# A change to a kernel

A Trainium2 kernel in raw Bass. Each change is traced through the code before it is run; then its result is given, and at the end why.

## The inputs

From the reference program:

~~~python
kernel_name = 'mk_seq_preln_d2_jaxref_r8_461a20'
~~~

The reference program's inputs, by name, type and shape:

~~~text
L0_attn_resid_pre: float32 [2, 1024, 256]
L0_attn_Wq: float32 [2048, 256]
L0_attn_Wk: float32 [2048, 256]
L0_attn_Wv: float32 [2048, 256]
L0_attn_Wo: float32 [256, 2048]
L0_ffn_w_gate_up: float32 [2048, 256]
L0_ffn_w_proj: float32 [256, 1024]
L1_attn_in_proj_weight: float32 [1024, 256]
L1_attn_conv1d_weight: float32 [512, 4]
L1_attn_x_proj_weight: float32 [160, 512]
L1_attn_dt_proj_weight: float32 [512, 128]
L1_attn_dt_proj_bias: float32 [512]
L1_attn_A_log: float32 [512, 16]
L1_attn_D: float32 [512]
L1_attn_out_proj_weight: float32 [256, 512]
L1_ffn_w_gate: float32 [256, 1024]
L1_ffn_w_up: float32 [256, 1024]
L1_ffn_w_down: float32 [1024, 256]
~~~

## The kernel

This version passes the check below. Parts that the changes do not touch are left out, as marked.

~~~python
import math
from contextlib import ExitStack
import numpy as np
import concourse.bass as bass
from concourse import mybir
F32 = mybir.dt.float32
F32R = mybir.dt.float32r
BF16 = mybir.dt.bfloat16
ACT = mybir.ActivationFunctionType
ALU = mybir.AluOpType
AX_X = mybir.AxisListType.X
P = 128
BANK = 512
B, S, D = 2, 1024, 256
KD = D // P
TILES = S // P
H, DH = 16, 128
PAIRS = H // 2
F = 4 * D
KF = F // P
GROUP = 64
DI, DN, DR, DC = 512, 16, 128, 4
DT = DI // P
RING = 4
HALF_UNITS = DN * 2
# ... lines 26 to 31 left out
def program(nc, x_in, slopes_in, wqk_in, wv_in, wo_in, wgu0_in, wp0_in, win_in, wx_in, wdt_in,
            wout_in, vec_in, alog_in, wgu1_in, wdn1_in, out):
    ctx = ExitStack()
    with ctx:
        def sem(name):
            return ctx.enter_context(nc.semaphore(name))
        def dram(name, shape, dt):
            return nc.dram_tensor(name, shape, dt).ap()
        def place(stack, name, shape, dt=F32):
            return stack.enter_context(nc.sbuf_tensor(name, shape, dt))
        x = place(ctx, "x", [P, B * TILES, D])
        ident = place(ctx, "ident", [P, P])
        ident_bf = place(ctx, "ident_bf", [P, P], BF16)
        half_neg = place(ctx, "half_neg", [P, TILES])
# ... lines 46 to 51 stand in the diff
        conv_w = vecs[:, 0:DT * DC]
        dt_bias = vecs[:, DT * DC:DT * (DC + 1)]
        skip_d = vecs[:, DT * (DC + 1):DT * (DC + 2)]
        ps = ctx.enter_context(nc.psum_tensor("ps", [P, 8, BANK], F32))
        bc_dram = dram("bc_dram", (B * 2 * DN, S), F32)
        NQ = KD * 2 * F + KF * D
        NG = NQ // GROUP
        NGU = KD * 2 * F
        mem = ExitStack()
# ... lines 61 to 67 left out
        mem = ExitStack()
# ... lines 69 to 71 left out
        mem = ExitStack()
        a_xh = place(mem, "a_xh", [P, KD, S], F32R)
        a_xl = place(mem, "a_xl", [P, KD, S], F32R)
# ... lines 75 to 84 left out
        bias = place(mem, "bias", [P, 2, S])
# ... lines 86 to 93 left out
        a_xn = prob[:, 0:TILES * D].rearrange("p (t d) -> p t d", d=D)
        def causal_row(qt):
            return qt * (qt + 1) // 2 * P, (qt + 1) * P
        late = ExitStack()
        win_hi = place(late, "win_hi", [P, KD, 2 * DI], F32R)
        win_lo = place(late, "win_lo", [P, KD, 2 * DI], F32R)
        wx_hi = place(late, "wx_hi", [P, DT, DR + 2 * DN], F32R)
        wx_lo = place(late, "wx_lo", [P, DT, DR + 2 * DN], F32R)
        wdt_hi = place(late, "wdt_hi", [P, DI], F32R)
# ... lines 103 to 109 stand in the diff
        dn_hi = place(mem, "dn_hi", [P, KF, D], F32R)
        dn_lo = place(mem, "dn_lo", [P, KF, D], F32R)
        f_xn = place(mem, "f_xn", [P, 2, D])
        f_xh = place(mem, "f_xh", [P, 2, D], F32R)
# ... lines 114 to 132 left out
        mem = ExitStack()
        m_delta = place(mem, "m_delta", [P, DT, S])
        uy_mem = ExitStack()
        m_u = place(uy_mem, "m_u", [P, DT, S])
        m_y = place(uy_mem, "m_y", [P, DT, S])
        uy_mem.close()
# ... lines 139 to 169 stand in the diff
        ends = {e: sem(f"{e}_phases") for e in ("sp", "pe", "act", "dve", "pool")}
        seen = sem("seen")
# ... lines 172 to 175 left out
        n_stat, n_mv, n_eps, n_rstd, n_xn, n_tp, n_hi, n_lo = (sem(n) for n in (
# ... lines 177 to 183 left out
        (fw_in, fw_hi, fw_lo, f_stat, f_mv, f_eps, f_rstd, f_xn_s, f_xt, f_xt_hi, f_xt_lo, f_gu, f_silu, f_hd,
         f_ss, f_ssp, f_inv_s, f_absd, f_step, f_sp, f_ht, f_ht_hi, f_ht_lo, f_dn, f_res, out_s) = (
            sem(n) for n in (
# ... lines 187 to 198 stand in the diff
                "scan_done", "hc_done", "y_added", "y_skip", "yz_done", "y_hi", "y_lo", "m_o_full", "m_o_added"))
        c_in = (c_in0, c_in1, c_in2, c_in3)
        block = ctx.enter_context(nc.Block())
        def phase_end(eng, me, number):
            eng.drain().then_inc(ends[me], 1)
            for other in ends:
                if other != me:
                    eng.wait_ge(ends[other], number)
        def passes(exact_weights=False):
            return ((0, 0), (1, 0)) if exact_weights else ((0, 0), (0, 1), (1, 0))
        def s_bank(n):
            return 2 * (n % 2)
        def unit(b, half, it, v, e):
# ... lines 212 to 219 stand in the diff
                sp.dma_start(x[:, b * TILES:(b + 1) * TILES, :],
                             x_in[b].rearrange("(t p) d -> p t d", p=P)).then_inc(x_in_s[b], 16)
            sp.dma_start(slopes[:, :], slopes_in).then_inc(const_in, 16)
            sp.dma_start(negA[:, :], alog_in).then_inc(const_in, 16)
# ... lines 224 to 246 left out
            sp.dma_start(q_raw[:, 0:NGU], wgu0_in).then_inc(q_in, 16)
            sp.dma_start(q_raw[:, NGU:NQ], wp0_in).then_inc(q_in, 16)
            sp.wait_ge(q_in, 32)
            phase_end(sp, "sp", PH_O1)
            at = 0
            for src, cols in ((win_in, KD * 2 * DI), (wx_in, DT * (DR + 2 * DN)), (wdt_in, DI), (wout_in, DT * D)):
                sp.dma_start(raw[:, at:at + cols], src).then_inc(mw_in, 16)
# ... lines 254 to 267 stand in the diff
                            sp.wait_ge(y_added, unit(b, half, it, v, 0) + 2)
                            sp.sem_inc(seen, 1)
                            sp.dma_start(m_C[:, v, :], bc_dram[bass.ds(it * RING + (v + 2 * DN * b + DN), 1), :]
# ... lines 271 to 278 stand in the diff
                sp.sem_inc(seen, 1)
# ... lines 280 to 292 stand in the diff
            return p * 20 + 8
        def use_of(k, last=False):
            if last:
# ... lines 296 to 299 left out
        def pe_qk(pe, p, m, count):
# ... lines 301 to 304 left out
            for c in range(2):
                bank = ps[:, s_bank(m) + c, :]
                seq = [(a, w, k) for a, w in passes() for k in range(KD)]
# ... lines 308 to 449 left out
        def pe_ffn(pe, kind, n_bodies):
# ... lines 451 to 512 left out
            body(final, end=True)
# ... lines 514 to 544 stand in the diff
                    pe.wait_ge(m_xd_read, 4 * (b + 1))
                for c in range(2):
                    if e == 0:
                        pe.wait_ge(m_xd_lo, 2 * b + c + 1)
                    for i, (a, w) in enumerate(passes()):
                        mm = nc.tensor.matmul(ps[:, (4 + 2 * e + c) % 8, :], (wdt_hi, wdt_lo)[w][:, e * P:(e + 1) * P],
# ... lines 551 to 566 stand in the diff
                        mm = nc.tensor.transpose(ps[:, 4 * half + t // 2, (t % 2) * 2 * P + e * P:
# ... lines 568 to 573 stand in the diff
                pe.wait_ge(scan_done, n + 3)
                for t in range(TILES):
                    if e == 0:
                        pe.wait_ge(ub_done, n * (TILES // 2) + (t + 1))
                    mm = nc.tensor.transpose(ps[:, 4 + 2 * e + t // 4, (t % 4) * P:(t % 4 + 1) * P],
                                             m_uB[:, v % 2, t, e * P:(e + 1) * P], ident[:, :])
                mm.then_inc(db_done, 1)
            def add_state(half, it, v, e, begin=False, end=False):
                pe.wait_ge(hc_done, unit(b, half, it, v, e) + 1)
                for c in range(2):
                    mm = nc.tensor.matmul(ps[:, 2 * e + c, :], ident[:, :],
                                          m_h[:, 2 * (v % 2) + e, c * BANK:(c + 1) * BANK],
                                          start=begin, stop=end)
                mm.then_inc(y_added, 1)
            last = DN // RING - 1
            for half in range(2):
                for e in range(2):
                    expand(half, 0, 0, e)
                    if half:
                        add_state(0, last, RING - 1, e, end=True)
                if half:
                    pe.wait_ge(y_skip, DT * b + 2)
                for v in range(1, RING):
                    for e in range(2):
                        expand(half, 0, v, e)
                        add_state(half, 0, v - 1, e, begin=(v == 1))
                with pe.Fori(1, last + 1) as it:
                    for v in range(RING):
                        for e in range(2):
                            expand(half, it, v, e)
                            if v:
                                add_state(half, it, v - 1, e)
                            else:
# ... lines 607 to 621 stand in the diff
            pe_attention(pe, 0)
            pe_attention(pe, 1)
            phase_end(pe, "pe", PH_A)
            pe_out(pe, 1, (0, 1, 2, 3))
            pe_quant(pe)
# ... lines 627 to 647 stand in the diff
            flat4, flat3 = "p a b c -> p (a b c)", "p a b -> p (a b)"
            def split_qk(p):
                act.wait_ge(w_in, p * 32 + 32)
                nc.scalar.activation(wqk_hi[:, :, :, :].rearrange(flat4), wqk_raw[:, :, :, :].rearrange(flat4),
                                     ACT.Copy).then_inc(w_hi_s, 1)
            def split_v(p):
                nc.scalar.activation(wv_hi[:, :, :].rearrange(flat3), wv_raw[:, :, :].rearrange(flat3),
                                     ACT.Copy).then_inc(w_hi_s, 1)
# ... lines 656 to 717 left out
        def act_ffn_weights(act, hi, cols):
            act.wait_ge(fw_in, 32)
            nc.scalar.activation(hi[:, :, :].rearrange("p k n -> p (k n)"), raw[:, cols], ACT.Copy).then_inc(fw_hi, 1)
# ... lines 721 to 766 left out
        def mamba_weights():
            flat3 = "p k n -> p (k n)"
            parts, at = [], 0
            for hi, lo, cols in ((win_hi, win_lo, KD * 2 * DI), (wx_hi, wx_lo, DT * (DR + 2 * DN)),
# ... lines 771 to 773 left out
                at += cols
            return parts
        def act_mamba_weights(act):
# ... lines 777 to 821 stand in the diff
            act.wait_ge(ut_full, 2 * b + 1)
            for c in range(2):
# ... lines 824 to 850 stand in the diff
            nc.scalar.activation(q_sgn[:, :], q_bf[:, :], ACT.Sign).then_inc(q_act, 1)
            gu, dn = (t[:, :, :].rearrange("p k n -> p (k n)") for t in (gu_hi, dn_hi))
            for n in range(12):
                act.wait_ge(q_tp, n + 1)
                nc.scalar.activation(gu[:, n * BANK:(n + 1) * BANK] if n < 8 else dn[:, (n - 8) * BANK:(n - 7) * BANK],
                                     ps[:, n % 4, :].bitcast(BF16)[:, 0:BANK], ACT.Copy).then_inc(q_ev, 1)
        @block.scalar
        def _(act):
# ... lines 859 to 861 left out
            nc.scalar.activation(negA[:, :], negA[:, :], ACT.Exp).then_inc(a_exp, 1)
            act_attention(act, 0)
            act_attention(act, 1)
            phase_end(act, "act", PH_A)
            act_quant(act)
# ... lines 867 to 883 stand in the diff
                dve.wait_ge(n_stat, TILES * n + t + 1)
                nc.vector.bn_aggr(mv[:, t, :], stats[:, t, :]).then_inc(n_mv, 1)
            dve.wait_ge(n_rstd, n + 1)
# ... lines 887 to 898 stand in the diff
                if not isinstance(p, int) or p != first:
                    dve.wait_ge(masked, (p - 1) * 16 + (8 * u + 8))
                nc.vector.tensor_scalar(bias[:, u, :], ramp[:, :], slopes[:, bass.ds((p - first) * 2 + u, 1)],
                                        None, ALU.mult).then_inc(bias_ready, 1)
            def qk(p, m):
                dve.wait_ge(hi_done, p * 4 + (m + 1))
                src = ps[:, s_bank(m):s_bank(m) + 2, :].rearrange("p a n -> p (a n)")
# ... lines 906 to 911 left out
            def scores(p, k, use):
                at, n = causal_row(k % 8)
# ... lines 914 to 927 left out
            def four(p, k0, use0, halfway=None):
                for i in range(4):
                    if i == 2 and halfway:
                        halfway()
                    scores(p, k0 + i, use0 + i)
                    if i:
                        recip(p, k0 + i - 1)
                recip(p, k0 + 3)
            def body(p, last):
# ... lines 937 to 944 left out
                if not last:
# ... lines 946 to 948 left out
                    four(p + 1, 0, B0 + NEXT_SCORES)
# ... lines 950 to 956 stand in the diff
            head_bias(first, 0)
# ... lines 958 to 964 left out
        def dve_attention_residual(dve, b):
            for i in range(TILES // 2):
                dve.wait_ge(o_full, TILES // 2 * b + i + 1)
# ... lines 968 to 977 stand in the diff
                for j in range(2):
                    row = x[:, bass.ds((p - first) * 2 + j, 1), :].rearrange("p o d -> p (o d)")
# ... lines 980 to 1077 left out
            residual(final, 1)
        def dve_mamba_weights(dve):
# ... lines 1080 to 1106 stand in the diff
            dve.wait_ge(m_xd_full, 4 * (b + 1))
            k = 0
            def did(ins):
                nonlocal k
                ins.then_inc(m_sp, 1)
                k += 1
                dve.wait_ge(m_sp, 5 * DT * b + k)
# ... lines 1114 to 1127 left out
        def dve_mamba_scan(dve, b):
            def state(half, it, v):
                for e in range(2):
                    n = unit(b, half, it, v, e)
                    dve.wait_ge(da_done, n + 1)
                    dve.wait_ge(y_added, n + 5)
                    dve.wait_ge(db_done, n + 5)
                    nc.vector.tensor_tensor_scan(m_h[:, 2 * (v % 2) + e, :], m_da[:, 2 * (v % 2) + e, :], drive(e),
                                                 0.0, ALU.mult, ALU.add).then_inc(scan_done, 1)
            with dve.Fori(0, DN // RING) as it:
                for v in range(RING):
# ... lines 1139 to 1166 stand in the diff
                return t[:, :].rearrange(G3, e=GROUP)
# ... lines 1168 to 1191 left out
        def _(dve):
# ... lines 1193 to 1195 left out
            dve.sem_inc(scan_done, 4)
# ... lines 1197 to 1200 left out
            phase_end(dve, "dve", PH_A)
            dve_quant(dve)
            dve_attention_residual(dve, 1)
# ... lines 1204 to 1218 stand in the diff
            nc.gpsimd.tensor_scalar(rstd[:, :], mv[:, :, 1], LN_EPS, None, ALU.add).then_inc(n_eps, 1)
            pool.wait_ge(n_eps, n + 1)
            nc.gpsimd.tensor_tensor(rstd[:, :], rstd[:, :], half_neg[:, :], ALU.pow).then_inc(n_rstd, 1)
        def pool_attention(pool, b):
# ... lines 1223 to 1235 left out
            def norm(p, k):
                at, n = causal_row(k % 8)
# ... lines 1238 to 1259 left out
        def pool_ffn_weights(pool, n, lo, hi, cols):
            pool.wait_ge(fw_hi, n + 1)
            nc.gpsimd.tensor_tensor(lo[:, :, :].rearrange("p k n -> p (k n)"), raw[:, cols],
                                    hi[:, :, :].bitcast(F32).rearrange("p k n -> p (k n)"),
                                    ALU.subtract).then_inc(fw_lo, 1)
# ... lines 1265 to 1301 left out
        def _(pool):
# ... lines 1303 to 1316 left out
            nc.gpsimd.affine_select(out=ramp[:, :], in_=ramp[:, :], compare_op=ALU.is_ge, fill=MASKED,
                                    base=S - P, pattern=[[-1, S]], channel_multiplier=1).then_inc(pool_const, 1)
            pool_attention(pool, 0)
            pool_attention(pool, 1)
            phase_end(pool, "pool", PH_A)
# ... lines 1322 to 1336 stand in the diff
    return [start * start ** i for i in range(n)]
def kernel(L0_attn_resid_pre, L0_attn_Wq, L0_attn_Wk, L0_attn_Wv, L0_attn_Wo, L0_ffn_w_gate_up, L0_ffn_w_proj,
# ... lines 1339 to 1343 left out
    def rows(w):
# ... lines 1345 to 1378 left out
~~~

## The check

Each version is built for the chip and then run in the instruction-level simulator with its race detector on. The run must end, and the outputs must be finite and agree with the reference within bounds. A version can fail by a data race, a semaphore race, a deadlock, NaN or inf, wrong values, a read of memory that it has not written, or a refusal by the build. The simulator fills memory that was never written with NaN and refuses most reads of bytes that still belong to an earlier tile.

## Change 1, to the kernel above

~~~diff
--- before.py
+++ after.py
@@ -46,6 +46,7 @@
         stats = place(ctx, "stats", [P, TILES, 6])
         mv = place(ctx, "mv", [P, TILES, 2])
         rstd = place(ctx, "rstd", [P, TILES])
+        act_scratch = place(ctx, "act_scratch", [P, 1])
         slopes = place(ctx, "slopes", [P, H])
         negA = place(ctx, "negA", [P, DN * DT])
         vecs = place(ctx, "vecs", [P, DT * (DC + 2)])
@@ -103,7 +104,12 @@
         wdt_lo = place(late, "wdt_lo", [P, DI], F32R)
         wout_hi = place(late, "wout_hi", [P, DT, D], F32R)
         wout_lo = place(late, "wout_lo", [P, DT, D], F32R)
-        raw = place(late, "raw", [P, NQ])
+        raw_mem = ExitStack()
+        raw = place(raw_mem, "raw", [P, NQ])
+        raw_mem.close()
+        m_xh1 = place(late, "m_xh1", [P, KD, S], F32R)
+        m_xl1 = place(late, "m_xl1", [P, KD, S], F32R)
+        raw_rest = place(late, "raw_rest", [P, NQ - 2 * KD * S])
         mem = ExitStack()
         gu_hi = place(mem, "gu_hi", [P, KD, 2 * F], F32R)
         gu_lo = place(mem, "gu_lo", [P, KD, 2 * F], F32R)
@@ -139,31 +145,35 @@
         xc_hi = place(mem, "xc_hi", [P, DT, S], F32R)
         xc_lo = place(mem, "xc_lo", [P, DT, S], F32R)
         m_xc = place(mem, "m_xc", [P, DT, S])
-        m_z = place(mem, "m_z", [P, DT, S])
-        m_uT = place(mem, "m_uT", [P, 2, TILES, 2 * P])
+        z_mem = ExitStack()
+        m_z = place(z_mem, "m_z", [P, DT, S])
+        z_mem.close()
+        m_yh = place(mem, "m_yh", [P, DT, S], F32R)
+        t_mem = ExitStack()
+        m_uT = place(t_mem, "m_uT", [P, 2, TILES, 2 * P])
+        t_mem.close()
+        m_yl = place(mem, "m_yl", [P, DT, S], F32R)
         m_bT = place(mem, "m_bT", [P, TILES, 2 * DN])
-        log_mem = ExitStack()
-        m_e = place(log_mem, "m_e", [P, DT, S])
-        m_l = place(log_mem, "m_l", [P, DT, S])
-        log_mem.close()
         pre = ExitStack()
-        m_xh = place(pre, "m_xh", [P, KD, S], F32R)
-        m_xl = place(pre, "m_xl", [P, KD, S], F32R)
-        m_xp = place(pre, "m_xp", [P, 2, DC - 1 + S])
-        m_dl_h = place(pre, "m_dl_h", [P, S], F32R)
-        m_dl_l = place(pre, "m_dl_l", [P, S], F32R)
-        m_bc = place(pre, "m_bc", [2 * DN, S])
+        m_xh0 = place(pre, "m_xh0", [P, KD, S], F32R)
+        m_xl0 = place(pre, "m_xl0", [P, KD, S], F32R)
+        low_mem = ExitStack()
+        m_xp = place(low_mem, "m_xp", [P, 2, DC - 1 + S])
+        m_dl_h = place(low_mem, "m_dl_h", [P, S], F32R)
+        m_dl_l = place(low_mem, "m_dl_l", [P, S], F32R)
+        m_bc = place(low_mem, "m_bc", [2 * DN, S])
+        low_mem.close()
+        m_l = place(pre, "m_l", [P, DT, S])
         pre.close()
         scan_mem = ExitStack()
         m_h = place(scan_mem, "m_h", [P, 4, S])
         m_C = place(scan_mem, "m_C", [P, RING, S])
         scan_mem.close()
-        post_mem = ExitStack()
-        m_yh = place(post_mem, "m_yh", [P, DT, S], F32R)
-        m_yl = place(post_mem, "m_yl", [P, DT, S], F32R)
-        post_mem.close()
         mem.close()
         late.close()
+        m_e = m_uT[:, :, :, :].rearrange("p h t c -> p (h t c)").rearrange("p (e n) -> p e n", n=S)
+        m_xn1 = m_uT[:, 0, :, :]
+        m_x = ((m_xh0, m_xl0), (m_xh1, m_xl1))
         m_da = m_y
         m_uB = m_u[:, :, :].rearrange("p a n -> p (a n)").rearrange("p (r t c) -> p r t c", r=2, c=2 * P)
         m_xn = m_y[:, 0:2, :].rearrange("p a n -> p (a n)").rearrange("p (t d) -> p t d", d=D)
@@ -187,12 +197,12 @@
                 "fw_in", "fw_hi", "fw_lo", "f_stat", "f_mv", "f_eps", "f_rstd", "f_xn", "f_xt_full", "f_xt_hi",
                 "f_xt_lo", "f_gu_full", "f_silu", "f_h_done", "f_sumsq", "f_meansq", "f_inv", "f_abs",
                 "f_step", "f_sparse", "f_ht_full", "f_ht_hi", "f_ht_lo", "f_dn_full", "f_res", "out_stored"))
-        (mw_in, mw_hi, mw_lo, m_pad, m_in_full, m_in_read, m_tap, m_conv, m_silu, m_xc_hi, m_xc_lo, m_xd_full,
+        (mw_in, mw_hi, mw_lo, m_pad, m_in_full, m_in_read, m_z_read, m_tap, m_conv, m_silu, m_xc_hi, m_xc_lo, m_xd_full,
          m_xd_read, m_xd_lo, m_bc_out, m_dt_full, m_dt_act, m_sp, m_pre, bt_full, bt_read, ut_full, ut0_read, ut1_read,
          c_in0, c_in1, c_in2, c_in3, da_done, ub_done,
          db_done, scan_done, hc_done, y_added, y_skip, yz_done, y_hi, y_lo, m_o_full, m_o_added) = (
             sem(n) for n in (
-                "mw_in", "mw_hi", "mw_lo", "m_pad", "m_in_full", "m_in_read", "m_tap", "m_conv", "m_silu",
+                "mw_in", "mw_hi", "mw_lo", "m_pad", "m_in_full", "m_in_read", "m_z_read", "m_tap", "m_conv", "m_silu",
                 "m_xc_hi", "m_xc_lo", "m_xd_full", "m_xd_read", "m_xd_lo", "m_bc_out", "m_dt_full", "m_dt_act",
                 "m_softplus", "m_pre", "bt_full", "bt_read", "ut_full", "ut0_read", "ut1_read",
                 "c_in0", "c_in1", "c_in2", "c_in3", "da_done", "ub_done", "db_done",
@@ -212,8 +222,7 @@
             return it * (2 * RING) + ((2 * b + half) * HALF_UNITS + 2 * v + e)
         def drive(e):
             return ps[:, 4 + 2 * e:6 + 2 * e, :].rearrange("p a n -> p (a n)")
-        (PH_A, PH_O1, PH_F0, PH_LN0, PH_M0, PH_MS0, PH_MP0, PH_LN1, PH_M1, PH_MS1, PH_MP1) = range(1, 12)
-        LN_M = (PH_LN0, PH_LN1)
+        PH_A, PH_O1, PH_F0, PH_M = range(1, 5)
         @block.sync
         def _(sp):
             for b in range(B):
@@ -254,14 +263,11 @@
                 at += cols
             sp.wait_ge(mw_in, 64)
             phase_end(sp, "sp", PH_F0)
-            sp.dma_start(raw[:, 0:NGU], wgu1_in).then_inc(fw_in, 16)
-            sp.dma_start(raw[:, NGU:NQ], wdn1_in).then_inc(fw_in, 16)
             for b in range(B):
-                phase_end(sp, "sp", LN_M[b])
                 sp.wait_ge(m_xd_read, 4 * (b + 1))
                 sp.dma_start(bc_dram[2 * DN * b:2 * DN * (b + 1), :], m_bc[:, :]).then_inc(m_bc_out, 16)
                 sp.wait_ge(m_bc_out, 16 * (b + 1))
-                phase_end(sp, "sp", LN_M[b] + 1)
+                sp.wait_ge(m_sp, 5 * DT * (b + 1))
                 for half in range(2):
                     with sp.Fori(0, DN // RING) as it:
                         for v in range(RING):
@@ -271,8 +277,10 @@
                                          .broadcast_to([P, S])).then_inc(c_in[v], 16)
                 for v in range(RING):
                     sp.wait_ge(c_in[v], 16 * 2 * (DN // RING) * (b + 1))
-                phase_end(sp, "sp", LN_M[b] + 2)
-                phase_end(sp, "sp", LN_M[b] + 3)
+            sp.wait_ge(m_in_full, 16 * B)
+            sp.dma_start(raw[:, 0:NGU], wgu1_in).then_inc(fw_in, 16)
+            sp.dma_start(raw[:, NGU:NQ], wdn1_in).then_inc(fw_in, 16)
+            phase_end(sp, "sp", PH_M)
             sp.wait_ge(fw_in, 32)
             with sp.Fori(0, B * TILES // 2) as it:
                 sp.wait_ge(f_res, (it + B * TILES // 2) * 2 + 2 + 2)
@@ -280,13 +288,13 @@
                 sp.dma_start(out[bass.ds(it * 2 * P, 2 * P), :].rearrange("(t p) d -> p t d", p=P),
                              x[:, bass.ds(it * 2, 2), :]).then_inc(out_s, 16)
             sp.wait_ge(out_s, 16 * (B * TILES // 2))
-        def pe_norm(pe, n, xn, LN=None):
+        def pe_norm(pe, n, xn, bank0=0):
             for half in range(2):
                 for k in range(KD):
                     for t in range(4):
                         if k == 0:
                             pe.wait_ge(n_xn, TILES * n + 4 * half + t + 1)
-                        mm = nc.tensor.transpose(ps[:, 2 * half + k, t * P:(t + 1) * P],
+                        mm = nc.tensor.transpose(ps[:, bank0 + 2 * half + k, t * P:(t + 1) * P],
                                                  xn[:, 4 * half + t, k * P:(k + 1) * P], ident[:, :])
                     mm.then_inc(n_tp, 1)
         def base(p):
@@ -514,31 +522,42 @@
             hidden_t(final, 1)
             down(final, 0)
             down(final, 1)
+        def pe_in_proj(pe, b, e, c, bank):
+            hi, lo = m_x[b]
+            seq = [(a, w, k) for a, w in passes() for k in range(KD)]
+            for i, (a, w, k) in enumerate(seq):
+                mm = nc.tensor.matmul(ps[:, bank, :], (win_hi, win_lo)[w][:, k, e * P:(e + 1) * P],
+                                      (hi, lo)[a][:, k, c * BANK:(c + 1) * BANK],
+                                      start=(i == 0), stop=(i == len(seq) - 1))
+            mm.then_inc(m_in_full, 1)
+        def pe_in_x(pe, b, chunks):
+            for n in chunks:
+                if n >= 4:
+                    pe.wait_ge(m_in_read, 16 * b + 2 * (n - 3))
+                pe_in_proj(pe, b, n // 2, n % 2, 4 + n % 4)
         def pe_mamba_pre(pe, b):
-            for e in range(2 * DT):
-                for c in range(2):
-                    n = 2 * e + c
-                    if n >= 8:
-                        pe.wait_ge(m_in_read, 16 * b + n - 7)
-                    seq = [(a, w, k) for a, w in passes() for k in range(KD)]
-                    for i, (a, w, k) in enumerate(seq):
-                        mm = nc.tensor.matmul(ps[:, n % 8, :], (win_hi, win_lo)[w][:, k, e * P:(e + 1) * P],
-                                              (m_xh, m_xl)[a][:, k, c * BANK:(c + 1) * BANK],
-                                              start=(i == 0), stop=(i == len(seq) - 1))
-                    mm.then_inc(m_in_full, 1)
-            pe.wait_ge(m_in_read, 16 * (b + 1))
-            for c in range(2):
+            def x_proj(k):
+                pe.wait_ge(m_xc_lo, DT * b + k + 1)
                 for part, (lo_c, hi_c) in enumerate(((0, DR), (DR, DR + 2 * DN))):
-                    for k in range(DT):
-                        if c == 0 and part == 0:
-                            pe.wait_ge(m_xc_lo, DT * b + k + 1)
+                    for c in range(2):
                         for a, w in passes():
-                            first = k == 0 and (a, w) == (0, 0)
                             mm = nc.tensor.matmul(ps[0:hi_c - lo_c, 2 * c + part, :],
                                                   (wx_hi, wx_lo)[w][:, k, lo_c:hi_c],
                                                   (xc_hi, xc_lo)[a][:, k, c * BANK:(c + 1) * BANK],
-                                                  start=first, stop=(k == DT - 1 and (a, w) == (1, 0)))
-                    mm.then_inc(m_xd_full, 1)
+                                                  start=(k == 0 and (a, w) == (0, 0)),
+                                                  stop=(k == DT - 1 and (a, w) == (1, 0)))
+                        if k == DT - 1:
+                            mm.then_inc(m_xd_full, 1)
+            if b:
+                pe.wait_ge(m_o_added, TILES // 2 * b)
+            x_proj(0)
+            if b == 0:
+                pe.wait_ge(m_in_read, 16)
+                pe_norm(pe, B + 1, m_xn1, 4)
+            for k in range(1, DT):
+                x_proj(k)
+            pe.wait_ge(m_in_read, 16 * (b + 1))
+            pe.wait_ge(n_lo, 4 * (B + 2))
             for e in range(DT):
                 if e == 2:
                     pe.wait_ge(m_xd_lo, 2 * (b + 1))
@@ -551,16 +570,21 @@
                                               (m_dl_h, m_dl_l)[a][:, c * BANK:(c + 1) * BANK],
                                               start=(i == 0), stop=(i == 2))
                 mm.then_inc(m_dt_full, 1)
-            pe.wait_ge(m_dt_act, 4 * DT * b + 3)
+            for e in range(DT):
+                pe.wait_ge(m_dt_act, 4 * DT * b + 3 * e + 3)
+                for c in range(2):
+                    pe_in_proj(pe, b, DT + e, c, (4 + 2 * e + c) % 8)
+            pe.wait_ge(m_z_read, DT * b + 1)
             for t in range(TILES):
                 mm = nc.tensor.transpose(ps[:, 4, t * 2 * DN:(t + 1) * 2 * DN], m_bc[:, t * P:(t + 1) * P],
                                          ident[0:2 * DN, 0:2 * DN])
             mm.then_inc(bt_full, 1)
             for half in range(2):
                 if half:
+                    pe.wait_ge(m_z_read, DT * (b + 1))
                     pe.wait_ge(bt_read, b + 1)
                 else:
-                    pe.wait_ge(m_dt_act, 4 * DT * b + 3 * DT)
+                    pe.wait_ge(m_z_read, DT * b + 3)
                 for e in range(2):
                     pe.wait_ge(m_sp, 5 * DT * b + 3 * DT + 2 * (2 * half + e) + 2)
                     for t in range(TILES):
@@ -568,6 +592,7 @@
                                                     (t % 2) * 2 * P + (e + 1) * P],
                                                  m_u[:, 2 * half + e, t * P:(t + 1) * P], ident[:, :])
                 mm.then_inc(ut_full, 1)
+            pe.wait_ge(ut1_read, 2 * (b + 1))
         def pe_mamba_scan(pe, b):
             def expand(half, it, v, e):
                 n = unit(b, half, it, v, e)
@@ -607,15 +632,17 @@
                                 add_state(half, it - 1, RING - 1, e)
             for e in range(2):
                 add_state(1, last, RING - 1, e, end=True)
-        def pe_mamba_post(pe, b):
-            pe.wait_ge(y_lo, DT * (b + 1))
+        def pe_mamba_out(pe, b, ks):
+            for k in ks:
+                pe.wait_ge(y_lo, DT * b + k + 1)
             for t in range(TILES):
-                cols = ps[:, t, 0:D]
-                seq = [(a, w, k) for a, w in passes() for k in range(DT)]
+                seq = [(a, w, k) for k in ks for a, w in passes()]
                 for i, (a, w, k) in enumerate(seq):
-                    mm = nc.tensor.matmul(cols, (m_yh, m_yl)[a][:, k, t * P:(t + 1) * P],
-                                          (wout_hi, wout_lo)[w][:, k, :], start=(i == 0), stop=(i == len(seq) - 1))
-                mm.then_inc(m_o_full, 1)
+                    mm = nc.tensor.matmul(ps[:, t // 2, (t % 2) * D:(t % 2 + 1) * D],
+                                          (m_yh, m_yl)[a][:, k, t * P:(t + 1) * P], (wout_hi, wout_lo)[w][:, k, :],
+                                          start=(k == 0 and i == 0), stop=(k == DT - 1 and i == len(seq) - 1))
+                if ks[-1] == DT - 1:
+                    mm.then_inc(m_o_full, 1)
         @block.tensor
         def _(pe):
             pe.wait_ge(pool_const, 4)
@@ -627,21 +654,31 @@
             phase_end(pe, "pe", PH_O1)
             pe_ffn(pe, 0, B * TILES // 2)
             phase_end(pe, "pe", PH_F0)
-            for b in range(B):
-                pe_norm(pe, B + b, m_xn)
-                phase_end(pe, "pe", LN_M[b])
-                pe_mamba_pre(pe, b)
-                phase_end(pe, "pe", LN_M[b] + 1)
-                pe_mamba_scan(pe, b)
-                phase_end(pe, "pe", LN_M[b] + 2)
-                pe_mamba_post(pe, b)
-                phase_end(pe, "pe", LN_M[b] + 3)
+            pe_norm(pe, B, m_xn)
+            pe.wait_ge(n_lo, 4 * (B + 1))
+            pe_in_x(pe, 0, range(8))
+            pe_mamba_pre(pe, 0)
+            pe_mamba_scan(pe, 0)
+            pe.wait_ge(scan_done, 4 + 2 * HALF_UNITS)
+            pe_in_x(pe, 1, range(4))
+            pe.wait_ge(y_skip, DT)
+            pe_mamba_out(pe, 0, (0, 1))
+            pe_in_x(pe, 1, range(4, 8))
+            pe_mamba_out(pe, 0, (2,))
+            pe_mamba_out(pe, 0, (3,))
+            pe_mamba_pre(pe, 1)
+            pe_mamba_scan(pe, 1)
+            pe.wait_ge(y_skip, 2 * DT)
+            pe_mamba_out(pe, 1, (0, 1))
+            pe_mamba_out(pe, 1, (2,))
+            pe_mamba_out(pe, 1, (3,))
+            phase_end(pe, "pe", PH_M)
             pe_ffn(pe, 1, B * TILES // 2)
-        def act_norm(act, n, hi):
+        def act_norm(act, n, hi, bank0=0):
             for half in range(2):
                 for k in range(KD):
                     act.wait_ge(n_tp, 4 * n + 2 * half + k + 1)
-                    nc.scalar.activation(hi[:, k, half * BANK:(half + 1) * BANK], ps[:, 2 * half + k, :],
+                    nc.scalar.activation(hi[:, k, half * BANK:(half + 1) * BANK], ps[:, bank0 + 2 * half + k, :],
                                          ACT.Copy).then_inc(n_hi, 1)
         def act_attention(act, b):
             first = PAIRS * b
@@ -777,45 +814,54 @@
             act.wait_ge(mw_in, 64)
             for whole, hi, _ in mamba_weights():
                 nc.scalar.activation(hi, whole, ACT.Copy).then_inc(mw_hi, 1)
+        def act_in_x(act, b, e):
+            if e == 0:
+                act.wait_ge(m_pad, b + 1)
+            if e >= 2:
+                act.wait_ge(m_conv, DT * b + e - 1)
+            for c in range(2):
+                act.wait_ge(m_in_full, 16 * b + 2 * e + c + 1)
+                bank = ps[:, 4 + (2 * e + c) % 4, :]
+                nc.scalar.activation(m_xp[:, e % 2, DC - 1 + c * BANK:DC - 1 + (c + 1) * BANK], bank,
+                                     ACT.Copy).then_inc(m_in_read, 1)
+                nc.scalar.activation(m_delta[:, e, c * BANK:(c + 1) * BANK], bank, ACT.Copy,
+                                     scale=conv_w[:, e * DC + DC - 1:e * DC + DC]).then_inc(m_in_read, 1)
         def act_mamba_pre(act, b):
-            act.wait_ge(m_pad, b + 1)
-            for e in range(2 * DT):
-                for c in range(2):
-                    act.wait_ge(m_in_full, 16 * b + 2 * e + c + 1)
-                    bank = ps[:, (2 * e + c) % 8, :]
-                    if e < DT:
-                        if e >= 2:
-                            act.wait_ge(m_conv, DT * b + e - 1)
-                        nc.scalar.activation(m_xp[:, e % 2, DC - 1 + c * BANK:DC - 1 + (c + 1) * BANK], bank,
-                                             ACT.Copy).then_inc(m_in_read, 1)
-                    else:
-                        nc.scalar.activation(m_z[:, e - DT, c * BANK:(c + 1) * BANK], bank,
-                                             ACT.Silu).then_inc(m_in_read, 1)
             for e in range(DT):
                 act.wait_ge(m_conv, DT * b + e + 1)
                 nc.scalar.activation(m_xc[:, e, :], m_delta[:, e, :], ACT.Silu).then_inc(m_silu, 1)
                 act.wait_ge(m_silu, DT * b + e + 1)
                 nc.scalar.activation(xc_hi[:, e, :], m_xc[:, e, :], ACT.Copy).then_inc(m_xc_hi, 1)
+                if e < 2:
+                    act_in_x(act, b, e + 2)
+                if e == 2 and b == 0:
+                    act_norm(act, B + 1, m_xh1, 4)
+            act_table(act, ACT.Exp)
             for c in range(2):
-                act.wait_ge(m_xd_full, 4 * b + 2 * c + 1)
+                act.wait_ge(m_xd_full, 4 * b + c + 1)
                 nc.scalar.activation(m_dl_h[:, c * BANK:(c + 1) * BANK], ps[:, 2 * c, :],
                                      ACT.Copy).then_inc(m_xd_read, 1)
-                act.wait_ge(m_xd_full, 4 * b + 2 * c + 2)
+            for c in range(2):
+                act.wait_ge(m_xd_full, 4 * b + 2 + c + 1)
                 nc.scalar.activation(m_bc[:, c * BANK:(c + 1) * BANK], ps[0:2 * DN, 2 * c + 1, :],
                                      ACT.Copy).then_inc(m_xd_read, 1)
+            act.wait_ge(m_silu, DT * (b + 1))
             for e in range(DT):
                 act.wait_ge(m_dt_full, DT * b + e + 1)
                 src = ps[:, (4 + 2 * e) % 8:(4 + 2 * e) % 8 + 2, :].rearrange("p a n -> p (a n)")
                 bias_e = dt_bias[:, e:e + 1]
-                if e == 0:
-                    act.wait_ge(m_silu, DT * (b + 1))
+                nc.scalar.activation(m_e[:, e, :], src, ACT.Abs, bias=bias_e).then_inc(m_dt_act, 1)
+                act.wait_ge(m_dt_act, 4 * DT * b + 3 * e + 1)
+                nc.scalar.activation(m_e[:, e, :], m_e[:, e, :], ACT.Exp, scale=-1.0).then_inc(m_dt_act, 1)
                 nc.scalar.activation(m_delta[:, e, :], src, ACT.Relu, bias=bias_e).then_inc(m_dt_act, 1)
-                nc.scalar.activation(m_e[:, e, :], src, ACT.Abs, bias=bias_e).then_inc(m_dt_act, 1)
-                act.wait_ge(m_dt_act, 4 * DT * b + 3 * e + 2)
-                nc.scalar.activation(m_e[:, e, :], m_e[:, e, :], ACT.Exp, scale=-1.0).then_inc(m_dt_act, 1)
             act.wait_ge(m_dt_act, 4 * DT * b + 3 * DT)
             for e in range(DT):
                 nc.scalar.activation(m_l[:, e, :], m_e[:, e, :], ACT.Ln, bias=1.0).then_inc(m_dt_act, 1)
+            for e in (0, 2, 3, 1):
+                act.wait_ge(m_in_full, 16 * b + 8 + 2 * e + 2)
+                nc.scalar.activation(m_z[:, e, :], ps[:, (4 + 2 * e) % 8:(4 + 2 * e) % 8 + 2, :]
+                                     .rearrange("p a n -> p (a n)"), ACT.Silu).then_inc(m_z_read, 1)
+            act_table(act, ACT.Exp)
             act.wait_ge(bt_full, b + 1)
             nc.scalar.activation(m_bT[:, :, :].rearrange("p t n -> p (t n)"), ps[:, 4, 0:2 * DN * TILES],
                                  ACT.Copy).then_inc(bt_read, 1)
@@ -824,27 +870,48 @@
                 nc.scalar.activation(m_uT[:, 0, 4 * c:4 * c + 4, :].rearrange("p t c -> p (t c)"),
                                      ps[:, 2 * c:2 * c + 2, :].rearrange("p a n -> p (a n)"),
                                      ACT.Copy).then_inc(ut0_read, 1)
+        def act_table(act, function):
+            nc.scalar.activation(act_scratch[:, :], ident[:, 0:1], function)
         def act_mamba_scan(act, b):
-            for half in range(2):
-                if half:
-                    act.wait_ge(ut1_read, 2 * (b + 1))
-                with act.Fori(0, DN // RING) as it:
-                    for v in range(RING):
-                        act.wait_ge(db_done, unit(b, half, it, v, 0) + 2)
-                        for t in range(TILES):
-                            nc.scalar.activation(m_uB[:, v % 2, t, :], m_uT[:, half, t, :], ACT.Copy,
-                                                 scale=m_bT[:, t, bass.ds(it * RING + v, 1)]).then_inc(ub_done, 1)
-                        for e in range(2):
-                            act.wait_ge(scan_done, unit(b, half, it, v, e) + 1)
-                            nc.scalar.activation(m_da[:, 2 * (v % 2) + e, :], m_delta[:, 2 * half + e, :], ACT.Exp,
-                                                 scale=negA[:, bass.ds(it * (RING * DT) + (DT * v + 2 * half + e), 1)]
-                                                 ).then_inc(da_done, 1)
-        def act_mamba_post(act, b):
-            if b == B - 1:
-                act_ffn_weights(act, gu_hi, slice(0, NGU))
-            for e in range(DT):
+            last = DN // RING - 1
+            def spread(half, it, v):
+                act.wait_ge(db_done, unit(b, half, it, v, 0) + 2)
+                for t in range(TILES):
+                    nc.scalar.activation(m_uB[:, v % 2, t, :], m_uT[:, half, t, :], ACT.Copy,
+                                         scale=m_bT[:, t, bass.ds(it * RING + v, 1)]).then_inc(ub_done, 1)
+            def decays(half, it, v):
+                for e in range(2):
+                    act.wait_ge(scan_done, unit(b, half, it, v, e) + 1)
+                    nc.scalar.activation(m_da[:, 2 * (v % 2) + e, :], m_delta[:, 2 * half + e, :], ACT.Exp,
+                                         scale=negA[:, bass.ds(it * (RING * DT) + (DT * v + 2 * half + e), 1)]
+                                         ).then_inc(da_done, 1)
+            def four(half, it, y0=False):
+                for v in range(RING):
+                    decays(half, it, v)
+                    if v < RING - 1:
+                        spread(half, it, v + 1)
+                    if y0 and v == 2:
+                        act_y_hi(act, b, 0)
+            act.wait_ge(ut0_read, 2 * (b + 1))
+            act.wait_ge(bt_read, b + 1)
+            spread(0, 0, 0)
+            act.wait_ge(ut_full, 2 * b + 2)
+            with act.Fori(0, last) as it:
+                four(0, it)
+                spread(0, it + 1, 0)
+            four(0, last)
+            act.wait_ge(ut1_read, 2 * (b + 1))
+            spread(1, 0, 0)
+            four(1, 0, y0=True)
+            spread(1, 1, 0)
+            with act.Fori(1, last - 1) as it:
+                four(1, it)
+                spread(1, it + 1, 0)
+            four(1, last)
+        def act_y_hi(act, b, half):
+            for e in (2 * half, 2 * half + 1):
                 act.wait_ge(yz_done, DT * b + e + 1)
-                nc.scalar.activation(m_yh[:, e, :], m_y[:, e, :], ACT.Copy).then_inc(y_hi, 1)
+                nc.scalar.activation(m_yh[:, e, :], m_xc[:, e, :], ACT.Copy).then_inc(y_hi, 1)
         def act_quant(act):
             act.wait_ge(q_step, 1)
             nc.scalar.activation(q_abs[:, :], q_bf[:, :], ACT.Abs).then_inc(q_act, 1)
@@ -867,17 +934,21 @@
             phase_end(act, "act", PH_O1)
             act_ffn(act, 0, B * TILES // 2)
             phase_end(act, "act", PH_F0)
-            for b in range(B):
-                act_norm(act, B + b, m_xh)
-                phase_end(act, "act", LN_M[b])
-                act_mamba_pre(act, b)
-                phase_end(act, "act", LN_M[b] + 1)
-                act_mamba_scan(act, b)
-                phase_end(act, "act", LN_M[b] + 2)
-                act_mamba_post(act, b)
-                phase_end(act, "act", LN_M[b] + 3)
+            act_norm(act, B, m_xh0)
+            act_in_x(act, 0, 0)
+            act_in_x(act, 0, 1)
+            act_mamba_pre(act, 0)
+            act_mamba_scan(act, 0)
+            act_in_x(act, 1, 0)
+            act_y_hi(act, 0, 1)
+            act_in_x(act, 1, 1)
+            act_mamba_pre(act, 1)
+            act_mamba_scan(act, 1)
+            act_y_hi(act, 1, 1)
+            act_ffn_weights(act, gu_hi, slice(0, NGU))
+            phase_end(act, "act", PH_M)
             act_ffn(act, 1, B * TILES // 2)
-        def dve_norm(dve, n, b, xn, lo, hi):
+        def dve_norm_xn(dve, n, b, xn):
             for t in range(TILES):
                 nc.vector.bn_stats(stats[:, t, :], x[:, b * TILES + t, :]).then_inc(n_stat, 1)
             for t in range(TILES):
@@ -887,12 +958,13 @@
             for t in range(TILES):
                 nc.vector.tensor_scalar(xn[:, t, :], x[:, b * TILES + t, :], mv[:, t, 0:1], rstd[:, t:t + 1],
                                         ALU.subtract, ALU.mult).then_inc(n_xn, 1)
+        def dve_norm_lo(dve, n, lo, hi, bank0=0):
             for half in range(2):
                 for k in range(KD):
                     dve.wait_ge(n_hi, 4 * n + 2 * half + k + 1)
                     cols = slice(half * BANK, (half + 1) * BANK)
-                    nc.vector.tensor_tensor(lo[:, k, cols], ps[:, 2 * half + k, :], hi[:, k, cols].bitcast(F32),
-                                            ALU.subtract).then_inc(n_lo, 1)
+                    nc.vector.tensor_tensor(lo[:, k, cols], ps[:, bank0 + 2 * half + k, :],
+                                            hi[:, k, cols].bitcast(F32), ALU.subtract).then_inc(n_lo, 1)
         def dve_attention(dve, b):
             first = PAIRS * b
             def head_bias(p, u):
@@ -950,7 +1022,8 @@
             if b:
                 dve.wait_ge(pt_full, 24 * first)
             dve.wait_ge(x_in_s[b], 16)
-            dve_norm(dve, b, b, a_xn, a_xl, a_xh)
+            dve_norm_xn(dve, b, b, a_xn)
+            dve_norm_lo(dve, b, a_xl, a_xh)
             if b == 0:
                 dve.wait_ge(const_in, 48)
                 dve.wait_ge(pool_const, 7)
@@ -968,10 +1041,10 @@
                 rows = x[:, b * TILES + 2 * i:b * TILES + 2 * i + 2, :].rearrange("p t d -> p (t d)")
                 nc.vector.tensor_tensor(rows, ps[:, 4 + i, :], rows, ALU.add).then_inc(o_added, 1)
         def dve_mamba_residual(dve, b):
-            for t in range(TILES):
-                dve.wait_ge(m_o_full, TILES * b + t + 1)
-                nc.vector.tensor_tensor(x[:, b * TILES + t, :], ps[:, t, 0:D],
-                                        x[:, b * TILES + t, :], ALU.add).then_inc(m_o_added, 1)
+            for i in range(TILES // 2):
+                dve.wait_ge(m_o_full, TILES * b + 2 * i + 2)
+                rows = x[:, b * TILES + 2 * i:b * TILES + 2 * i + 2, :].rearrange("p t d -> p (t d)")
+                nc.vector.tensor_tensor(rows, ps[:, i, :], rows, ALU.add).then_inc(m_o_added, 1)
         def dve_ffn(dve, kind, n_bodies):
             first = kind * n_bodies
             def norm_stats(p):
@@ -1080,27 +1153,37 @@
             for n, (whole, hi, lo) in enumerate(mamba_weights()):
                 dve.wait_ge(mw_hi, n + 1)
                 nc.vector.tensor_tensor(lo, whole, hi.bitcast(F32), ALU.subtract).then_inc(mw_lo, 1)
-        def dve_mamba_pre(dve, b):
+        def dve_pad(dve):
             for s in range(2):
                 mm = nc.vector.memset(m_xp[:, s, 0:DC - 1], 0.0)
             mm.then_inc(m_pad, 1)
-            for e in range(DT):
-                dve.wait_ge(m_in_read, 16 * b + 2 * e + 2)
-                for w in range(DC):
-                    tap = conv_w[:, e * DC + w:e * DC + w + 1]
-                    src = m_xp[:, e % 2, w:w + S]
-                    if w == 0:
-                        nc.vector.tensor_scalar(m_delta[:, e, :], src, tap, None, ALU.mult).then_inc(m_tap, 1)
-                    else:
-                        dve.wait_ge(m_tap, (DC - 1) * (DT * b + e) + w)
-                        nc.vector.scalar_tensor_tensor(m_delta[:, e, :], src, tap, m_delta[:, e, :], ALU.mult,
-                                                       ALU.add).then_inc(m_tap if w < DC - 1 else m_conv, 1)
-            for e in range(DT):
+        def dve_mamba_pre(dve, b):
+            def conv(e):
+                dve.wait_ge(m_in_read, 16 * b + 4 * (e + 1))
+                for w in range(DC - 1):
+                    if w:
+                        dve.wait_ge(m_tap, (DC - 2) * (DT * b + e) + w)
+                    nc.vector.scalar_tensor_tensor(m_delta[:, e, :], m_xp[:, e % 2, w:w + S],
+                                                   conv_w[:, e * DC + w:e * DC + w + 1], m_delta[:, e, :], ALU.mult,
+                                                   ALU.add).then_inc(m_tap if w < DC - 2 else m_conv, 1)
+            def xc_low(e):
                 dve.wait_ge(m_xc_hi, DT * b + e + 1)
                 nc.vector.tensor_tensor(xc_lo[:, e, :], m_xc[:, e, :], xc_hi[:, e, :].bitcast(F32),
                                         ALU.subtract).then_inc(m_xc_lo, 1)
+            conv(0)
+            conv(1)
+            if b:
+                dve_mamba_residual(dve, b - 1)
+            xc_low(0)
+            conv(2)
+            xc_low(1)
+            conv(3)
+            xc_low(2)
+            xc_low(3)
+            if b == 0:
+                dve_norm_lo(dve, B + 1, m_xl1, m_xh1, 4)
             for c in range(2):
-                dve.wait_ge(m_xd_read, 4 * b + 2 * c + 1)
+                dve.wait_ge(m_xd_read, 4 * b + c + 1)
                 cols = slice(c * BANK, (c + 1) * BANK)
                 nc.vector.tensor_tensor(m_dl_l[:, cols], ps[:, 2 * c, :], m_dl_h[:, cols].bitcast(F32),
                                         ALU.subtract).then_inc(m_xd_lo, 1)
@@ -1139,28 +1222,41 @@
                     state(0, it, v)
             state(1, 0, 0)
             dve.wait_ge(y_added, 8 + (2 * b + 1) * HALF_UNITS)
-            dve_mamba_skip(dve, 0)
-            for v in range(1, RING):
-                state(1, 0, v)
+            for e in range(2):
+                dve_mamba_skip(dve, b, e)
+            state(1, 0, 1)
+            for e in range(2):
+                dve_mamba_gate(dve, b, e)
+            state(1, 0, 2)
+            state(1, 0, 3)
+            for e in range(2):
+                dve_mamba_y_lo(dve, b, e)
             with dve.Fori(1, DN // RING) as it:
                 for v in range(RING):
                     state(1, it, v)
-        def dve_mamba_skip(dve, half):
-            for e in range(2):
-                at = 2 * half + e
-                nc.vector.scalar_tensor_tensor(m_xc[:, at, :], m_xc[:, at, :], skip_d[:, at:at + 1],
-                                               ps[:, 2 * e:2 * e + 2, :].rearrange("p a n -> p (a n)"),
-                                               ALU.mult, ALU.add).then_inc(y_skip, 1)
+        def dve_mamba_skip(dve, b, e):
+            at = 2 * (e % 2)
+            nc.vector.scalar_tensor_tensor(m_xc[:, e, :], m_xc[:, e, :], skip_d[:, e:e + 1],
+                                           ps[:, at:at + 2, :].rearrange("p a n -> p (a n)"),
+                                           ALU.mult, ALU.add).then_inc(y_skip, 1)
+        def dve_mamba_gate(dve, b, e):
+            dve.wait_ge(y_skip, DT * b + e + 1)
+            nc.vector.tensor_tensor(m_xc[:, e, :], m_xc[:, e, :], m_z[:, e, :], ALU.mult).then_inc(yz_done, 1)
+        def dve_mamba_y_lo(dve, b, e):
+            dve.wait_ge(y_hi, DT * b + e + 1)
+            nc.vector.tensor_tensor(m_yl[:, e, :], m_xc[:, e, :], m_yh[:, e, :].bitcast(F32),
+                                    ALU.subtract).then_inc(y_lo, 1)
         def dve_mamba_post(dve, b):
-            dve_mamba_skip(dve, 1)
-            for e in range(DT):
-                dve.wait_ge(y_skip, DT * b + e + 1)
-                nc.vector.tensor_tensor(m_y[:, e, :], m_xc[:, e, :], m_z[:, e, :], ALU.mult).then_inc(yz_done, 1)
-            for e in range(DT):
-                dve.wait_ge(y_hi, DT * b + e + 1)
-                nc.vector.tensor_tensor(m_yl[:, e, :], m_y[:, e, :], m_yh[:, e, :].bitcast(F32),
-                                        ALU.subtract).then_inc(y_lo, 1)
-            dve_mamba_residual(dve, b)
+            if b < B - 1:
+                dve.wait_ge(hc_done, 2 * HALF_UNITS * (b + 1))
+                dve_pad(dve)
+            for e in range(2, DT):
+                dve.wait_ge(y_added, 8 + 2 * HALF_UNITS * (b + 1) - DT + 1 + e)
+                dve_mamba_skip(dve, b, e)
+            for e in range(2, DT):
+                dve_mamba_gate(dve, b, e)
+            for e in range(2, DT):
+                dve_mamba_y_lo(dve, b, e)
         def dve_quant(dve):
             G3 = "p (g e) -> p g e"
             def groups(t):
@@ -1204,15 +1300,18 @@
             phase_end(dve, "dve", PH_O1)
             dve_ffn(dve, 0, B * TILES // 2)
             phase_end(dve, "dve", PH_F0)
-            for b in range(B):
-                dve_norm(dve, B + b, b, m_xn, m_xl, m_xh)
-                phase_end(dve, "dve", LN_M[b])
-                dve_mamba_pre(dve, b)
-                phase_end(dve, "dve", LN_M[b] + 1)
-                dve_mamba_scan(dve, b)
-                phase_end(dve, "dve", LN_M[b] + 2)
-                dve_mamba_post(dve, b)
-                phase_end(dve, "dve", LN_M[b] + 3)
+            dve_norm_xn(dve, B, 0, m_xn)
+            dve_norm_lo(dve, B, m_xl0, m_xh0)
+            dve_pad(dve)
+            dve_norm_xn(dve, B + 1, 1, m_xn1)
+            dve_mamba_pre(dve, 0)
+            dve_mamba_scan(dve, 0)
+            dve_mamba_post(dve, 0)
+            dve_mamba_pre(dve, 1)
+            dve_mamba_scan(dve, 1)
+            dve_mamba_post(dve, 1)
+            dve_mamba_residual(dve, 1)
+            phase_end(dve, "dve", PH_M)
             dve_ffn(dve, 1, B * TILES // 2)
         def pool_norm(pool, n):
             pool.wait_ge(n_mv, TILES * (n + 1))
@@ -1322,15 +1421,12 @@
             phase_end(pool, "pool", PH_O1)
             pool_ffn(pool, 0, B * TILES // 2)
             phase_end(pool, "pool", PH_F0)
+            pool_norm(pool, B)
+            pool_norm(pool, B + 1)
             for b in range(B):
-                pool_norm(pool, B + b)
-                phase_end(pool, "pool", LN_M[b])
-                phase_end(pool, "pool", LN_M[b] + 1)
                 pool_mamba_scan(pool, b)
-                phase_end(pool, "pool", LN_M[b] + 2)
-                if b == B - 1:
-                    pool_ffn_weights(pool, 0, gu_lo, gu_hi, slice(0, NGU))
-                phase_end(pool, "pool", LN_M[b] + 3)
+            pool_ffn_weights(pool, 0, gu_lo, gu_hi, slice(0, NGU))
+            phase_end(pool, "pool", PH_M)
             pool_ffn(pool, 1, B * TILES // 2)
 def _alibi_slopes(n):
     start = 2 ** (-2 ** (-(math.log2(n) - 3)))
~~~

### Trace

1. Hunks in order.
 - Placement: `act_scratch` is new. `raw` (24 KiB) now shares bytes with `m_xh1`, `m_xl1` and `raw_rest`. `m_yh` shares with `m_z`, `m_yl` with `m_uT`, and `m_l` with `m_xp`/`m_dl_h`/`m_dl_l`. `m_e` and `m_xn1` become views of `m_uT`.
 - Semaphores: `m_z_read` is added, and the per-batch phases become `PH_M`.
 - SP: the softplus wait is now `m_sp`, and the FFN weight loads move behind `m_in_full`.
 - PE: `pe_norm` takes a bank base. The in-projection splits into x (banks 4-7) and z, `x_proj` runs per k, and `pe_mamba_out` takes partial k lists over banks 0-3.
 - ACT: adds `act_in_x`, the z reads, table warmers, a restructured scan and `act_y_hi`.
 - DVE: norm is split, conv has three taps, the gate is in place in `m_xc`, and the residual takes two tiles per bank.
 - Pool: both norms come first, with no phases between batches.

2. Do the `raw` aliases fit? NQ = 4096+2048 = 6144 floats. `m_xh1` and `m_xl1` take 2048 each and `raw_rest` 2048, so the total is equal. The mamba weights in `raw` are consumed before `PH_F0`. SP refills `raw` after `m_in_full >= 32`; each batch gives 8 x and 8 z increments, so every read of `m_xh1`/`m_xl1` has ended. This closes.

3. Does the norm of batch 1 collide? `m_xn1` is written by DVE and transposed into banks 4-7 after `m_in_read >= 16` (four per e, four e). ACT copies it to `m_xh1`, DVE subtracts, and PE waits `n_lo >= 16` (four norms of four) before the dt matmuls reuse banks 4-7. `x_proj` stays in banks 0-3. `m_e` overwrites `m_xn1` only after ACT has waited on all of `n_tp`. Closed by those waits.

4. Does conv keep its sum? ACT writes `m_delta` as x times tap 3 and copies x to `m_xp`. DVE adds taps 0, 1, 2. `m_tap` gives two per e, and w=1,2 wait 2(4b+e)+1 and +2. For e=0, `m_in_read >= 16*b+4` covers both halves. ACT for e=2 waits `m_conv >= 4b+1`, which frees slot 0. The sum matches.

5. Can batch 0's early part deadlock? PE chunk 4 waits `m_in_read` 2 and chunk 7 waits 8, both from e=0 and e=1. ACT reaches e=2 after conv 0 and e=3 after conv 1. PE's `x_proj(0)` needs `xc_low(0)`, which DVE issues before conv 2. PE then waits 16, and ACT's `act_norm` stands after `act_in_x` of e=3. No cycle.

6. Are the z banks free? z e uses banks 4,5 / 6,7 / 0,1 / 2,3, each after `m_dt_act` 3e+3, so Abs and Relu have read the dt bank. ACT reads z in order 0,2,3,1. Count 1 frees bank 4 for the `m_bc` transposes, count 3 frees banks 0-3, and count 4 the rest. Matches.

7. Are low aliases safe? `m_l` (16384 bytes) lies over `m_xp` (8216), `m_dl_h` and most of `m_dl_l`; `m_bc` begins past both `m_l` and `m_C`. The Ln writes follow every dt matmul. SP fills `m_C` only after `m_sp >= 20(b+1)`. Before batch 1 rewrites `m_xp`, DVE waits `hc_done >= 64` and ACT waits `m_pad >= 2`.

8. Does the interleaved scan tail hang? Half 1: DVE runs state 0, skip, state 1, gate, states 2 and 3, `y_lo`. ACT calls `act_y_hi` after the decays of v=2 and the spread of v=3; it needs `yz_done` 2, issued before state 2. `m_yh[0]` replaces `m_z[0]` after its gate, and `m_yl[0:2]` covers the half-0 `m_uT`, finished with by then. Post waits 71 and 72 on `y_added` against a total of 8+64 = 72. No cycle appears.

9. Does batch 1's projection start cleanly? PE waits `scan_done >= 68` = 4+64, so banks 4-7 are free. It then waits `y_skip >= 4`, freeing banks 0-3. Chunk 7 waits `m_in_read` 24, supplied by `act_in_x(act, 1, 1)`. `m_o_full` gives 8 per batch, and the residual waits 2, 4, 6, 8. `x_proj` of batch 1 waits `m_o_added >= 4`. Ordering is sound.

10. Do the partial sums in banks 0-3 survive between calls of `pe_mamba_out`? Output is `ps[:, t // 2, (t % 2) * D:(t % 2 + 1) * D]`, with `start=(k == 0 and i == 0)`. Call `(0, 1)`:
 - t=0: six matmuls into bank 0 columns 0-255, the first with start.
 - t=1: six matmuls into bank 0 columns 256-511, the first again with start.
 The Trainium skill's PSUM page states that a start matmul clears the written bits over the whole 2 KiB bank in each quadrant written, data untouched. All 128 partitions are written, so t=1's start clears the bits of columns 0-255. The k=0,1 sum of t=0 remains as data with clear bits.

11. Call `(2,)`: for t=0, k=2, i=0, start is false. The bits of columns 0-255 are clear, so this matmul overwrites and sets them. The next two passes and call `(3,)` add. Final t=0 holds k=2 and k=3 only. t=1 keeps its bits and holds all four k. The middle case t=4/t=5 in bank 2 and the last, t=6/t=7 in bank 3, behave alike: every even t loses half of the 512 inner channels. The removed code gave each t its own bank and ran all k in one group; nothing in the new lines restores the bits.

12. Does the residual hide it? `dve_mamba_residual` adds `ps[:, i, :]` to x for both tiles, in both batches, so by the PSUM page's account of the chip even tiles of x carry a finite but truncated Mamba output, which then feeds the second FFN. Losing two of four k blocks is far more than rounding.

13. Remaining: Pool's `gu_lo` sits over `m_u` and ACT's `gu_hi` over `m_delta`. ACT passes `yz_done` of batch 1 first, hence after every scan unit, and Pool follows `fw_hi`. `act_scratch` is written and read by nobody else. Both close.

14. The printed waits order the accesses traced, and no cycle was found. The fault certain on every schedule is the second start flag in a shared bank while the even tile's group is still open. The run should end with finite outputs that disagree with the reference.

Verdict before the run: it gives wrong values (chance of passing: 5 in 100).

### Result

The version deadlocked.

~~~text
DeadlockException: Deadlock detected!
simulate(): machine quiescent with 18 timeline(s) still parked — deadlock:
  core 0 I-10547: parked on SemWait { wait: SyncWait { sync_type: semaphore, id: 203, ant_name: Some("scan_done"), wait_mode: sem_ge_reg, wait_value: None, wait_reg: Some("Pool_tmp_10544") }, receive_overhead_ns: 35 }
  core 0 I-10783: parked on SemWait { wait: SyncWait { sync_type: semaphore, id: 203, ant_name: Some("scan_done"), wait_mode: sem_ge_reg, wait_value: None, wait_reg: Some("PE_tmp_3777") }, receive_overhead_ns: 12 }
  core 0 I-216: parked on SemWait { wait: SyncWait { sync_type: semaphore, id: 205, ant_name: Some("y_added"), wait_mode: sem_ge_reg, wait_value: None, wait_reg: Some("SP_tmp_213") }, receive_overhead_ns: 0 }
  core 0 I-7194: parked on SemWait { wait: SyncWait { sync_type: semaphore, id: 203, ant_name: Some("scan_done"), wait_mode: sem_ge_imm, wait_value: Some(57), wait_reg: None }, receive_overhead_ns: 8 }
[cut]
~~~

## Trying a fix

The parked wait on `scan_done` for 57 is ACT's in `decays(1, last, 0)`: `unit(0, 1, 3, 0, 0)` is 24+32 = 56, plus one. Half 1 calls `four` for `it` 0, then `act.Fori(1, last - 1)` with `last` = 3, which runs only `it` = 1. Group 2 gets no decays, so `da_done` stops at 32+16 = 48. DVE's scan 48 needs 49, leaving `scan_done` at 4+48 = 52, and PE, Pool and SP park behind it. The loop must end at `last`, as in half 0. The second fault is in steps 10 and 11: an odd tile's start clears the bits of the even tile's open sum. Each tile's four k must finish before its neighbour starts; one `pe_mamba_out` call per batch supplies that with the shared banks kept.

~~~diff
--- before.py
+++ after.py
@@ -663,14 +663,10 @@
             pe_in_x(pe, 1, range(4))
             pe.wait_ge(y_skip, DT)
-            pe_mamba_out(pe, 0, (0, 1))
             pe_in_x(pe, 1, range(4, 8))
-            pe_mamba_out(pe, 0, (2,))
-            pe_mamba_out(pe, 0, (3,))
+            pe_mamba_out(pe, 0, range(DT))
             pe_mamba_pre(pe, 1)
             pe_mamba_scan(pe, 1)
             pe.wait_ge(y_skip, 2 * DT)
-            pe_mamba_out(pe, 1, (0, 1))
-            pe_mamba_out(pe, 1, (2,))
-            pe_mamba_out(pe, 1, (3,))
+            pe_mamba_out(pe, 1, range(DT))
             phase_end(pe, "pe", PH_M)
             pe_ffn(pe, 1, B * TILES // 2)
@@ -905,5 +901,5 @@
             four(1, 0, y0=True)
             spread(1, 1, 0)
-            with act.Fori(1, last - 1) as it:
+            with act.Fori(1, last) as it:
                 four(1, it)
                 spread(1, it + 1, 0)
~~~

ACT now supplies 32 `da_done` per half, so the scans reach 64 per batch and the spreads match the groups. In each output tile all twelve matmuls run together; a later start in the bank clears only bits that a finished sum no longer needs, and `m_o_full` still gives eight per batch. ACT's `act_in_x` is fed before PE waits on the last `y_lo`. The remaining risk is a race in the aliases that the deadlock hid. Chance of passing: 85 in 100.

The patched version passed the check.

The run confirms that the hang is gone and the outputs agree; the patched version was not run on a chip. The loop edit cures the deadlock. No run tested the `pe_mamba_out` edit alone, so it is not proven. It orders more than needed: it gives up the partial k lists, and all k now wait for the last `y_lo`. "Each tile's four k must finish before its neighbour starts" is false: a start on the even tile alone, with the stop on the odd tile alone, would serve.

## Why change 1 failed

The deciding rule, from the code, is that producer and consumer must run the same units. Before the change one `act.Fori(0, DN // RING)` per half covered every group. A chip would hang too: the counts come from the code, and the Trainium skill's page on debugging hangs lists unsatisfiable semaphore waits as a cause. The start/stop hunk has no part in the hang; there, each tile's own bank used to protect the sums.

The trace in hindsight. Step 8 went wrong. It followed only group 0 of half 1 and closed with "No cycle appears", never expanding `with act.Fori(1, last - 1) as it:`. Half 0 was printed just above as `act.Fori(0, last)` followed by `four(0, last)`, which covers 0 to 3. The handover shows the gap as well: `spread(1, 2, 0)` is followed directly by `four(1, 3)`. Step 9's start of batch 1, which needs `scan_done` 68, is never reached, and step 14 repeats the false "no cycle was found" and draws from it the false "The run should end".

Steps 10 to 12 name a second fault that the PSUM page supports. No run shows it, because the deadlock comes first and the patched version, which finishes each tile's sum before the next tile's start, mends both together.

To carry over. When a loop is peeled and software-pipelined on one engine, write out its trip list with the constants filled in and compare its total of increments with the units that the other engines wait for, in each half separately.
